# A change to a kernel

A Trainium2 kernel in raw Bass for eight cores. Each change is traced through the code before it is run; then its result is given, and at the end why.

## The inputs

From the reference program:

~~~python
kernel_name = 'mk_cond_seq_d4_seqx_r4_36b2bd'
~~~

The reference program's inputs, by name, type and shape, before any split over the cores:

~~~text
x: float32 [64, 64, 256]
cond_256: float32 [64, 64]
L0_cond_norm_w: float32 [256, 64]
L0_cond_up_w: float32 [2048, 256]
L0_cond_down_w: float32 [256, 1024]
L1_cond_attn_gamma_w: float32 [256, 64]
L1_cond_attn_beta_w: float32 [256, 64]
L1_cond_W_q: float32 [256, 256]
L1_cond_W_k: float32 [256, 256]
L1_cond_W_v: float32 [256, 256]
L1_cond_W_o: float32 [256, 256]
L1_cond_attn_alpha_w: float32 [256, 64]
L1_cond_ffn_gamma_w: float32 [256, 64]
L1_cond_ffn_beta_w: float32 [256, 64]
L1_cond_gate_w: float32 [1024, 256]
L1_cond_hidden_w: float32 [1024, 256]
L1_cond_out_w: float32 [256, 1024]
L1_cond_out_b: float32 [256]
L1_cond_ffn_alpha_w: float32 [256, 64]
L2_cond_weight: float32 [256]
L2_cond_bias: float32 [256]
L2_cond_lin_w: float32 [256, 64]
L2_cond_lin_b: float32 [256]
L3_cond_Wd: float32 [128, 256]
L3_cond_bd: float32 [128]
L3_cond_Wu: float32 [256, 128]
L3_cond_bu: float32 [256]
L3_cond_Wdd: float32 [32768, 64]
L3_cond_bdd: float32 [32768]
L3_cond_Wdu: float32 [32768, 64]
L3_cond_bdu: float32 [32768]
~~~

## The kernel

This version passes the check below. Parts that the changes do not touch are left out, as marked.

~~~python
from contextlib import ExitStack
import numpy as np
import concourse.bass as bass
from concourse import mybir
F32 = mybir.dt.float32
F32R = mybir.dt.float32r
BF16 = mybir.dt.bfloat16
I32 = mybir.dt.int32
ALU = mybir.AluOpType
ACT = mybir.ActivationFunctionType
P = 128
CORES = 8
BATCH, L, D = 64, 64, 256
C = 64
FF = 1024
BN = 128
HEAD = 16
NB = BATCH // CORES
TOK = NB * L
DC = D // P
FC = FF // P
TILES = TOK // P
BLOCKS = 2
BT = TOK // BLOCKS
BS = NB // BLOCKS
QUARTERS = 4
QW = FF // QUARTERS
HYPER = BN * D
PIECE = 2048
CHUNKS = HYPER // PIECE
PAIRS = NB // 2
MAGIC = 1.5 * 2.0 ** 23
RSQRT_SEED = float(0x5F3759DF)
SCORE_SCALE = (HEAD / D) ** 0.5
# ... lines 35 to 44 stand in the diff
def three_pass(tensor, out, stationary, moving, start, stop):
    (s_hi, s_lo), (m_hi, m_lo) = stationary, moving
    tensor.matmul(out, s_hi, m_hi, start=start, stop=False)
    tensor.matmul(out, s_hi, m_lo, start=False, stop=False)
# ... lines 49 to 54 stand in the diff
    out_tiles = out.rearrange("(i p) d -> p i d", p=P)
    with ExitStack() as whole:
        def sem(name):
            return whole.enter_context(nc.semaphore(name))
        def sbuf(name, shape, dtype=F32, stack=whole):
            return stack.enter_context(nc.sbuf_tensor(name, shape, dtype))
        def bank(name):
            return whole.enter_context(nc.psum_tensor(name, [P, 512], F32))
        def shared(pad, *alternatives):
            made = []
            for tensors in alternatives:
                with ExitStack() as s:
                    made.append([sbuf(*t, stack=s) for t in tensors])
            def room(shape, dtype):
                return -(-int(np.prod(shape[1:])) * (2 if dtype == BF16 else 4) // 32) * 32
            sbuf(pad, [P, max(sum(room(*t[1:]) for t in tensors) for tensors in alternatives) // 4])
            return made
# ... lines 72 to 74 left out
        ones_bd = sbuf("ones_bd", [P, 32])
        warm = sbuf("warm", [P, 2])
        cond2 = sbuf("cond2", [P, 32])
# ... lines 78 to 84 stand in the diff
        rstd = sbuf("rstd", [P, TILES])
        newton = sbuf("newton", [P, 3, TILES])
# ... lines 87 to 94 stand in the diff
        y_t = sbuf("y_t", [P, DC, BT])
# ... lines 96 to 111 stand in the diff
            [("ones", [P, P], F32), ("ident_bf", [P, P], BF16),
             ("cond_in", [C, NB], F32), *((n, [P, TILES], F32) for n in ("absmax", "q_step", "q_inv", "y_scale")),
             *((n, [P, 1], F32) for n in ("abs_sum", "w_scale", "w_rec")), ("condw_in", [C, 8 * D], F32), ("ct_rows", [P, 512], F32), ("gelu", [P, 3, QW], F32), ("prod", [P, 2, FF], F32), ("rounded", [P, FF], F32),
             ("quant", [P, 2, FF], BF16), ("q_t", [P, 2, FC, P], BF16), ("wd_q", [P, FC, D], BF16),
# ... lines 116 to 135 stand in the diff
        bank_t = bank("bank_t")
        bank_h = bank("bank_h")
        bank_g = bank("bank_g")
# ... lines 139 to 143 left out
        s_ps = [bank_u0, bank_s]
        d_out = [[bank_o, bank_u0], [bank_p, bank_s]]
        def proj_bank(g, which):
            return (bank_g, bank_u1)[(3 * g + (KEY, QUERY, VALUE).index(which)) % 2]
        ct_ps = bank_s[:, :].rearrange("p (w c j b) -> p w j c b", w=2, c=DC, j=4)[:, :, :, :, 0:NB]
        ct0_ps = bank_p[:, 0:DC * NB].rearrange("p (c b) -> p c b", c=DC)
# ... lines 150 to 169 stand in the diff
        a_up_done, gelu_done, prod_done, absmax_done, small_done, round_done, quant_done = (
            sem("a_" + n) for n in ("up_done", "gelu_done", "prod_done", "absmax_done", "small_done", "round_done", "quant_done"))
        y_scale_made = sem("a_y_scale_made")
        q_turned, qt_made, a_down_done, a_resid_done = sem("q_turned"), sem("qt_made"), sem("a_down_done"), sem("a_resid_done")
        hy_done, hy_made = sem("hy_done"), sem("hy_made")
# ... lines 175 to 188 stand in the diff
        c_yt_made, c_y_turned, c_resid_done = sem("c_yt_made"), sem("c_y_turned"), sem("c_resid_done")
        wd_ld, wu_ld = ([sem(f"{w}_ld{g}") for g in range(BLOCKS)] for w in ("wd", "wu"))
        c_used = sem("c_used")
        wd_made, wu_made, stats_done, stat_step = sem("wd_made"), sem("wu_made"), sem("stats_done"), sem("stat_step")
        d_xn_made, d_turned, d_xt_made, d_xb_made, d_down_done, d_relu_done, d_out_done, d_res_made, stored = (
            sem("d_" + n) for n in ("xn_made", "turned", "xt_made", "xb_made", "down_done", "relu_done", "out_done", "res_made", "stored"))
        def slot_of(piece):
            return ring[:, piece % SLOTS]
        def loaded(piece):
            return ring_ld[piece % SLOTS], 16 * (piece // SLOTS + (piece % SLOTS >= DOWN))
        def norm_index(stage, g):
            return 2 * "BC".index(stage) + g
        with nc.Block() as block:
            @block.sync
            def _(sp):
                def load(piece, source):
                    sp.dma_start(slot_of(piece), source).then_inc(ring_ld[piece % SLOTS], 16)
                def store_chunks(i):
                    sp.wait_ge(hy_made, 2 * i + 2)
                    for j in range(4):
                        rows = adapter[:, 2 * i * PIECE:(2 * i + 2) * PIECE].rearrange("r (k j n) -> r k j n", k=2, j=4)
                        sp.dma_start(rows[:, :, j], hy_out[32 * j:32 * j + 2 * NB, i % 2]).then_inc(hy_st[i % 2], 16)
                def place_values(g):
                    if g == 0:
                        sp.wait_ge(v_zero, 1)
                    sp.wait_ge(v_made, g + 1)
                    for p in range(2):
                        for j in range(2):
                            sp.dma_start(v_bd[j * L:(j + 1) * L, g * BS + p:(g + 1) * BS:2, j].rearrange("p i a b -> p i (a b)"),
                                         v_raw[p * L:(p + 1) * L, :, j * P:(j + 1) * P]).then_inc(v_ld[g], 16)
# ... lines 219 to 225 stand in the diff
                        sp.wait_ge(up_lo_pool, 2)
# ... lines 227 to 234 stand in the diff
                        sp.wait_ge(hy_done, HYPER_PIECE.index(before) + 1)
                    load(piece, w_hyper[k])
                def load_ffn(i):
                    sp.wait_ge(hy_done, HYPER_PIECE.index(FFN_PIECE[i] - SLOTS) + 1)
# ... lines 239 to 250 left out
                for part in range(2):
                    sp.dma_start(cond2[part * C:(part + 1) * C, part * NB:(part + 1) * NB], cond_t).then_inc(cond2_ld, 16)
# ... lines 253 to 255 left out
                load(DOWN, w_down)
# ... lines 257 to 263 stand in the diff
                for k in range(2, 5):
# ... lines 265 to 291 left out
                for g in range(BLOCKS):
                    for part, (w, ld) in enumerate(((wd, wd_ld), (wu, wu_ld))):
                        rows = adapter[part * NB + g * BS:part * NB + (g + 1) * BS].rearrange("b (p f) -> p b f", p=P)
# ... lines 295 to 300 left out
            def _(pool):
# ... lines 302 to 306 left out
                pool.memset(ones[:, :], 1.0).then_inc(ones_made, 1)
                pool.memset(ones_bd[:, :], 0.0).then_inc(bd_ones_made, 1)
                for j in range(2):
                    pool.wait_ge(bd_ones_made, j + 1)
                    pool.memset(ones_bd[j * L:(j + 1) * L, j * HEAD:(j + 1) * HEAD], 1.0).then_inc(bd_ones_made, 1)
# ... lines 312 to 320 stand in the diff
                                       wa_hi[:, q].rearrange("p c f -> p (c f)").bitcast(F32), ALU.subtract).then_inc(up_lo_pool, 1)
                def split_a(t):
                    pool.wait_ge(a_hi_made, t + 1)
# ... lines 324 to 359 stand in the diff
                    pool.tensor_tensor(act_lo[:, m], act_f[:, m % 2], act_hi[:, m].bitcast(F32), ALU.subtract).then_inc(act_lo_made, 1)
                def whole_weights(g, part, half):
                    w, ld, made = ((wd, wd_ld, wd_made), (wu, wu_ld, wu_made))[part]
                    seqs = slice(g * BS + 2 * half, g * BS + 2 * half + 2)
                    pool.wait_ge(ld[g], 16)
# ... lines 365 to 372 stand in the diff
                    if m < 6:
# ... lines 374 to 377 left out
            def _(act):
# ... lines 379 to 396 left out
                def quants_out(t):
                    act.wait_ge(q_turned, t + 1)
                    wait(act, a_down_done, t - 1)
                    act.activation(q_t[:, t % 2], turned_q.rearrange("p (b c) -> p b c", c=P), ACT.Identity).then_inc(qt_made, 1)
                def hyper_out(k):
# ... lines 402 to 411 stand in the diff
                        act.wait_ge(step_done, BASE_STEPS)
# ... lines 413 to 423 stand in the diff
                up_high(0)
# ... lines 425 to 435 left out
                act.wait_ge(*loaded(DOWN))
                act.activation(wd_q[:, :, :].rearrange("p a b -> p (a b)"), slot_of(DOWN), ACT.Abs,
                               accum_out=abs_sum[:, :]).then_inc(abs_made, 1)
                act.wait_ge(ct_rows_done, 1)
# ... lines 440 to 447 stand in the diff
                        act.wait_ge(ct_done, 1)
# ... lines 449 to 451 left out
                    quants_out(t - 1)
# ... lines 453 to 460 stand in the diff
                    gelu_of(t, 3)
                    if t == 2:
                        act.wait_ge(a_resid_done, 2)
# ... lines 464 to 486 stand in the diff
                        act.wait_ge(v_ld[g - 1], 4 * 16)
                    act.activation(v_raw[:, :, :].rearrange("p a b -> p (a b)"), proj_bank(g, VALUE)[:, :], ACT.Identity).then_inc(v_made, 1)
                def exponent(b):
                    act.wait_ge(shift_done, b + 1)
                    act.activation(prob[:, b % 2], prob[:, b % 2], ACT.Exp).then_inc(exp_done, 1)
                def turned_out(b):
# ... lines 493 to 509 stand in the diff
                act.wait_ge(a_resid_done, 3)
# ... lines 511 to 523 stand in the diff
                        squares(3, sq_made)
# ... lines 525 to 530 left out
                    if b == 2:
                        ffn_high(1, 1)
# ... lines 533 to 548 stand in the diff
                    act.wait_ge(c_up_done, M + 1)
                    wait(act, c_prod_done, M - 1)
                    act.activation(silu[:, m % 2], c_u[m % 2][:, 0:BT], ACT.Silu).then_inc(silu_done, 1)
# ... lines 552 to 563 left out
                def relu(T):
                    g, i = divmod(T, 2)
                    tok = slice(i * P, (i + 1) * P)
                    act.wait_ge(d_down_done, T + 1)
                    act.activation(down[:, g, tok], d_low[i][:, 0:P], ACT.Relu, bias=b_down).then_inc(d_relu_done, 1)
                def results_out(T):
                    g, i = divmod(T, 2)
                    act.wait_ge(d_out_done, T + 1)
                    act.activation(result[:, T], d_out[g][i][:, 0:D], ACT.Copy).then_inc(d_res_made, 1)
# ... lines 573 to 589 stand in the diff
                        relu(T)
# ... lines 591 to 593 left out
            def _(dve):
# ... lines 595 to 672 left out
                def normalise(g):
                    for t in (2 * g, 2 * g + 1):
                        dve.tensor_scalar(xn[:, t], X[:, t], rstd[:, t:t + 1], None, ALU.mult).then_inc(n_xn_made, 1)
                def condition(stage, g):
# ... lines 677 to 692 stand in the diff
                    dve.tensor_tensor_reduce(out=xn[:, 2 * g + 1], in0=X[:, 2 * g + 1], in1=X[:, 2 * g + 1], scale=1.0, scalar=0.0,
                                             op0=ALU.mult, op1=ALU.add, accum_out=sumsq[:, 2 * g + 1:2 * g + 2]).then_inc(sq_dve, 1)
# ... lines 695 to 720 left out
                for t in range(TILES):
# ... lines 722 to 752 left out
                    if t == 3:
                        condition("B", 0)
                    if t == 0:
# ... lines 756 to 784 stand in the diff
                    dve.wait_ge(score_done, b + 1)
                    dve.tensor_reduce(row_max, scores, mybir.AxisListType.X, ALU.max).then_inc(max_done, 1)
                    dve.wait_ge(max_done, b + 1)
                    wait(dve, p_turned, b - 1)
                    dve.tensor_tensor(prob[:, b % 2].rearrange("p (a l) -> p a l", l=L), scores,
                                      row_max.unsqueeze(2).to_broadcast([P, 8, L]), ALU.subtract).then_inc(shift_done, 1)
                def attend(p):
# ... lines 792 to 799 stand in the diff
                    wait(dve, b_y_turned, g)
                    dve.tensor_tensor(y_t[:, :, :].rearrange("p c (b l) -> p c b l", l=L),
                                      bank_g[:, :].rearrange("p (c b l) -> p c b l", c=DC, l=L),
# ... lines 803 to 808 left out
                def last_squares(g):
                    t = 2 * g + 1
                    dve.wait_ge(b_resid_done, g + 1)
                    dve.tensor_tensor_reduce(out=xn[:, t], in0=X[:, t], in1=X[:, t], scale=1.0, scalar=0.0,
                                             op0=ALU.mult, op1=ALU.add, accum_out=sumsq[:, t:t + 1]).then_inc(sq_last, 1)
                def block_seed(g):
                    tiles = slice(2 * g, 2 * g + 2)
# ... lines 816 to 831 stand in the diff
                        dve.wait_ge(base_ld, 16)
                        for i in range(2):
                            step(dve.scalar_tensor_tensor(out=base[:, i], in0=base_in[:, 2 * i + 1], scalar=0.1,
                                                          in1=base_in[:, 2 * i], op0=ALU.mult, op1=ALU.add))
                        assert steps[0] == BASE_STEPS
                    if b == 1:
# ... lines 838 to 845 stand in the diff
                        attend((b - 3) // 2)
# ... lines 847 to 849 left out
                for i in range(3):
# ... lines 851 to 857 stand in the diff
                    dve.wait_ge(silu_done, M + 1)
                    wait(dve, act_hi_made, M - 1)
                    wait(dve, act_lo_made, M - 1)
                    dve.tensor_tensor(act_f[:, m % 2], c_u[m % 2][:, BT:2 * BT], silu[:, m % 2], ALU.mult).then_inc(c_prod_done, 1)
# ... lines 862 to 899 left out
                for m in range(FC):
# ... lines 901 to 910 left out
                    if m == 5:
                        rsqrt_step(second)
                        rsqrt_step(second, last=True)
# ... lines 914 to 920 stand in the diff
                        c_scale(0)
# ... lines 922 to 947 left out
            def _(pe):
# ... lines 949 to 1010 left out
                def turn_back():
                    for i in range(2):
                        for c in range(DC):
                            ins = pe.transpose(bank_t[:, i * D + c * P:i * D + (c + 1) * P], y_t[:, c, i * P:(i + 1) * P], ident[:, :])
                    return ins
# ... lines 1016 to 1024 stand in the diff
                    if g == 0:
                        pe.wait_ge(a_h_made, TILES)
                    else:
# ... lines 1028 to 1041 stand in the diff
                        pe.wait_ge(prod_done, QUARTERS * (TILES - 1) + 2)
                    else:
# ... lines 1044 to 1071 stand in the diff
                    wait(pe, pt_made, b)
                    if b == 0:
                        pe.wait_ge(qt_made, TILES)
# ... lines 1075 to 1077 left out
                def attend(b):
# ... lines 1079 to 1090 left out
                    for half in range(2):
                        for pair in range(2):
                            rows = slice(32 * (2 * half + pair), 32 * (2 * half + pair + 1))
                            pe.matmul(o_ps[b // 2 % 2][rows, 1, :, b % 2], ones_bd[:, :], turned[:, :, pair, half * L:(half + 1) * L],
                                      start=True, stop=True)
                    for c in range(DC):
                        for half in range(2):
                            for pair in range(2):
                                rows = slice(32 * (2 * half + pair), 32 * (2 * half + pair + 1))
                                ins = pe.matmul(o_ps[b // 2 % 2][rows, 0, c, b % 2],
                                                v_bd[:, b, :, :, c * 4 + half * 2 + pair].rearrange("p a b -> p (a b)"),
# ... lines 1102 to 1118 stand in the diff
                    if g == 0:
                        pe.wait_ge(n_hg_made, BLOCKS)
                    else:
                        pe.wait_ge(n_hg_made, BLOCKS + 1)
                    turn_back().then_inc(b_y_turned, 1)
                def c_turn(g):
                    pe.wait_ge(n_xn_made, 2 * (norm_index("C", g) + 1))
                    pe.wait_ge(b_resid_done, g + 1)
                    turn_block(g).then_inc(n_turned, 1)
                def c_up(g, m):
# ... lines 1129 to 1137 stand in the diff
                    if M == 1:
                        pe.wait_ge(pt_made, NB)
                    wait(pe, c_prod_done, M - 1)
# ... lines 1141 to 1177 left out
                def d_down(T):
# ... lines 1179 to 1187 left out
                    for s in range(2):
                        tok, here = slice((2 * i + s) * L, (2 * i + s + 1) * L), slice(s * L, (s + 1) * L)
                        for c in range(DC):
                            for half in range(2):
                                cols = slice(c * BN + half * 64, c * BN + (half + 1) * 64)
# ... lines 1193 to 1195 left out
                def d_up(T):
# ... lines 1197 to 1205 left out
                    for c in range(DC + 1):
                        for s in range(2):
                            rows, tok = slice(s * L, (s + 1) * L), slice((2 * i + s) * L, (2 * i + s + 1) * L)
# ... lines 1209 to 1314 left out
def kernel(**inputs):
# ... lines 1316 to 1323 left out
    vectors = np.concatenate([i["L1_cond_out_b"].reshape(DC, P), i["L2_cond_weight"].reshape(DC, P),
# ... lines 1325 to 1331 stand in the diff
    w_attn = np.stack([chunked(w) for w in (wq, wk, wv, i["L1_cond_W_o"].T)], 1).reshape(P, -1)
    w_ffn = np.stack([chunked(i[f"L1_cond_{a}_w"].T).reshape(P, PIECE) for a in ("gate", "hidden", "out")])
    w_hyper = np.concatenate([i["L3_cond_Wdd"].reshape(BN, DC, P, C).transpose(3, 2, 1, 0).reshape(C, HYPER),
# ... lines 1335 to 1338 left out
    shared = {
# ... lines 1340 to 1342 left out
    shared = {k: np.ascontiguousarray(a) for k, a in shared.items()}
    in_maps = []
    for core in range(CORES):
# ... lines 1346 to 1353 left out
    result = run_bass_kernel_spmd(nc, in_maps, core_ids=list(range(CORES)))
    return np.concatenate([result.results[core]["out"].reshape(NB, L, D) for core in range(CORES)])
~~~

## The check

Each version is built for the chip and then run in the instruction-level simulator with its race detector on. The run must end, and the outputs must be finite and agree with the reference within bounds. A version can fail by a data race, a semaphore race, a deadlock, NaN or inf, wrong values, a read of memory that it has not written, or a refusal by the build. The simulator fills memory that was never written with NaN and refuses most reads of bytes that still belong to an earlier tile.

## Change 1, to the kernel above

~~~diff
--- before.py
+++ after.py
@@ -35,10 +35,10 @@
 C_NORM, C_AG, C_AB, C_AA, C_FG, C_FB, C_FA, C_LIN = range(8)
 CT_STEPS, BASE_STEPS = 6, 8
 SLOTS = 4
-UP_01, UP_23, DOWN, ATTN = range(4)
+UP_01, UP_23, DOWN = range(3)
 FFN_AFTER = 7
-HYPER_PIECE = [4 + k + (3 if k >= FFN_AFTER else 0) for k in range(CHUNKS)]
-FFN_PIECE = [4 + FFN_AFTER + i for i in range(3)]
+HYPER_PIECE = [3 + k + (3 if k >= FFN_AFTER else 0) for k in range(CHUNKS)]
+FFN_PIECE = [3 + FFN_AFTER + i for i in range(3)]
 def wait(eng, sem, value):
     if value > 0:
         eng.wait_ge(sem, value)
@@ -49,6 +49,7 @@
     return tensor.matmul(out, s_lo, m_hi, start=False, stop=stop)
 HYPER_AT_A, HYPER_AT_B, HYPER_AT_C = {1: (0,), 2: (1, 2), 3: (3, 4)}, {2: 7, 3: 8, 4: 9, 5: 10, 6: 11, 7: 12}, {1: 15}
 QUERY, KEY, VALUE = range(3)
+KEYS_ACT = 3
 def build(nc, x, cond_t, cond_w, vectors, masks, w_up, w_down, w_attn, w_ffn, w_hyper, w_base, out):
     adapter = nc.dram_tensor("adapter_weights", (2 * NB, HYPER), F32, kind="Internal").ap()
     x_tiles = x.rearrange("(i p) d -> p i d", p=P)
@@ -78,7 +79,7 @@
         vec = sbuf("vec", [P, 11])
         out_b, l2_w, l2_b, lin_b, b_up = (vec[:, 2 * i:2 * i + 2] for i in range(5))
         b_down = vec[:, 10:11]
-        mask = sbuf("mask", [P, 2])
+        mask = sbuf("mask", [P, 6])
         CT = sbuf("CT", [P, 8, DC, NB])
         l2_w2 = sbuf("l2_w2", [P, DC])
         sumsq = sbuf("sumsq", [P, TILES])
@@ -87,8 +88,8 @@
         stats = sbuf("stats", [P, TILES, 6])
         moments = sbuf("moments", [P, TILES, 2])
         base = sbuf("base", [P, 2, D])
-        wb_hi = sbuf("wb_hi", [P, 4, DC, D], F32R)
-        wb_lo = sbuf("wb_lo", [P, 4, DC, D], F32R)
+        wb = sbuf("wb", [P, 4, DC, D])
+        hb = [sbuf(f"hb{g}", [P, DC, BT]) for g in range(BLOCKS)]
         h = sbuf("h", [P, DC, BT])
         h_hi = [sbuf(f"h_hi{g}", [P, DC, BT], F32R) for g in range(BLOCKS)]
         h_lo = [sbuf(f"h_lo{g}", [P, DC, BT], F32R) for g in range(BLOCKS)]
@@ -96,16 +97,14 @@
         v_bd = sbuf("v_bd", [P, NB, 2, HEAD, 8])
         hy_out = sbuf("hy_out", [P, 2, 2, 512])
         recip = sbuf("recip", [P, DC, P])
-        o_norm = sbuf("o_norm", [P, DC, P])
         s_max = sbuf("s_max", [P, 2, 8])
         (ring,), (wd, wu) = shared(
             "ring_pad", [("ring", [P, SLOTS, PIECE], F32)], [("wd", [P, NB, D], F32), ("wu", [P, NB, D], F32)])
-        (wa_hi, wa_lo), (km1_hi, km1_lo, q1_hi, q1_lo, o0_hi, o0_lo, o1_hi, o1_lo) = shared(
+        (wa_hi, wa_lo), (km1, q1, o0, o1) = shared(
             "up_pad",
             [(n, [P, QUARTERS, DC, 2 * QW], F32R) for n in ("wa_hi", "wa_lo")],
-            [(n, [P, 4, DC * BS, L], F32R) for n in ("km1_hi", "km1_lo")]
-            + [(n, [P, DC * BS, 2, L], F32R) for n in ("q1_hi", "q1_lo")]
-            + [(n, [P, DC, BT], F32R) for n in ("o0_hi", "o0_lo", "o1_hi", "o1_lo")])
+            [("km1", [P, 4, DC * BS, L], F32), ("q1", [P, DC * BS, 2, L], F32)]
+            + [(n, [P, DC, BT], F32) for n in ("o0", "o1")])
         (ones, ident_bf, cond_in, absmax, q_step, q_inv, y_scale, abs_sum, w_scale, w_rec,
           condw_in, ct_rows, gelu, prod, rounded, quant, q_t, wd_q, base_in, a_h, a_hi, a_lo), (wc_hi, wc_lo) = shared(
             "ffn_pad",
@@ -116,20 +115,17 @@
              ("base_in", [P, 4, D], F32), ("a_h", [P, 2, DC, P], F32), ("a_hi", [P, 2, DC, P], F32R),
              ("a_lo", [P, 2, DC, P], F32R)],
             [("wc_hi", [P, 3, PIECE], F32R), ("wc_lo", [P, 3, PIECE], F32R)])
-        (km0_hi, km0_lo), (act_hi, act_lo) = shared(
-            "km_pad", [(n, [P, 4, DC * BS, L], F32R) for n in ("km0_hi", "km0_lo")],
+        (km0,), (act_hi, act_lo) = shared(
+            "km_pad", [("km0", [P, 4, DC * BS, L], F32)],
             [(n, [P, FC, BT], F32R) for n in ("act_hi", "act_lo")])
-        (q0_hi, q0_lo, k_hi, k_lo, prob, prob_t, v_raw), (silu, act_f, x_t, x_b, result, down) = shared(
+        (q0, prob, prob_t, v_raw), (silu, act_f, x_t, x_b, result, down) = shared(
             "attn_pad",
-            [(n, [P, DC * BS, 2, L], F32R) for n in ("q0_hi", "q0_lo")]
-            + [(n, [P, DC * BS, L], F32R) for n in ("k_hi", "k_lo")]
+            [("q0", [P, DC * BS, 2, L], F32)]
             + [(n, [P, 2, 512], F32) for n in ("prob", "prob_t")] + [("v_raw", [P, 2, D], F32)],
             [(n, [P, 2, BT], F32) for n in ("silu", "act_f")]
             + [(n, [P, 2, DC, BT], F32) for n in ("x_t", "x_b")]
             + [("result", [P, TILES, D], F32), ("down", [P, 2, BT], F32)])
-        km = [(km0_hi, km0_lo), (km1_hi, km1_lo)]
-        q_parts = [(q0_hi, q0_lo), (q1_hi, q1_lo)]
-        o_parts = [(o0_hi, o0_lo), (o1_hi, o1_lo)]
+        km, q_half, attended = [km0, km1], [q0, q1], [o0, o1]
         bank_u0, bank_u1 = bank("bank_u0"), bank("bank_u1")
         bank_o = bank("bank_o")
         bank_p = bank("bank_p")
@@ -150,20 +146,19 @@
         ya_ps = bank_s[:, 0:D]
         turned_q = bank_p[:, :].bitcast(BF16)
         o_ps = [bank[:, :].rearrange("p (w c s l) -> p w c s l", w=2, c=DC, s=2) for bank in (bank_o, bank_u1)]
-        cond_in_ld, condw_ld, cond2_ld, vec_ld, base_ld = (
-            sem(n) for n in ("cond_in_ld", "condw_ld", "cond2_ld", "vec_ld", "base_ld"))
+        cond_in_ld, condw_ld, cond2_ld, vec_ld, base_ld, wb_ld = (
+            sem(n) for n in ("cond_in_ld", "condw_ld", "cond2_ld", "vec_ld", "base_ld", "wb_ld"))
         x_ld = [sem(f"x_ld{g}") for g in range(BLOCKS)]
         up_ld = [sem(f"up_ld{q}") for q in range(QUARTERS)]
         ring_ld = [sem(f"ring_ld{s}") for s in range(SLOTS)]
-        cond2_zero, ident_made, ones_made, bd_ones_made, v_zero, km_zero = (
-            sem(n) for n in ("cond2_zero", "ident_made", "ones_made", "bd_ones_made", "v_zero", "km_zero"))
+        cond2_zero, ident_made, ones_made, bd_ones_made, v_zero = (
+            sem(n) for n in ("cond2_zero", "ident_made", "ones_made", "bd_ones_made", "v_zero"))
         ct0_done, ct_rows_done, ct_rows_made, ct_done, tanh_made, step_done = (
             sem(n) for n in ("ct0_done", "ct_rows_done", "ct_rows_made", "ct_done", "tanh_made", "step_done"))
         up_hi_made, up_lo_dve, up_lo_pool = sem("up_hi_made"), sem("up_lo_dve"), sem("up_lo_pool")
         abs_made, abs_summed, w_rec_made, wdq_made = (
             sem("abs_made"), sem("abs_summed"), sem("w_rec_made"), sem("wdq_made"))
-        attn_hi_made, attn_lo_made, ffn_hi_made, ffn_lo_made = (
-            sem("attn_hi_made"), sem("attn_lo_made"), sem("ffn_hi_made"), sem("ffn_lo_made"))
+        ffn_hi_made, ffn_lo_made = sem("ffn_hi_made"), sem("ffn_lo_made")
         sq_act, sq_dve, sq_made, sq_last = (sem(n) for n in ("sq_act", "sq_dve", "sq_made", "sq_last"))
         a_xn_made, a_turned, a_h_made, a_hi_made, a_lo_dve, a_lo_pool = (
             sem(n) for n in ("a_xn_made", "a_turned", "a_h_made", "a_hi_made", "a_lo_dve", "a_lo_pool"))
@@ -175,14 +170,12 @@
         hy_st = [sem(f"hy_st{i}") for i in range(2)]
         n_xn_made, n_turned, n_hg_made, n_h_made, n_hi_made, n_lo_made = (
             sem("n_" + n) for n in ("xn_made", "turned", "hg_made", "h_made", "hi_made", "lo_made"))
-        k_done, q_done, v_done, k_hi_made, k_lo_made, q_hi_made, q_lo_made, v_made = (
-            sem("b_" + n) for n in ("k_done", "q_done", "v_done", "k_hi_made", "k_lo_made", "q_hi_made", "q_lo_made", "v_made"))
-        km_hi_placed, km_lo_placed = sem("b_km_hi_placed"), sem("b_km_lo_placed")
+        k_done, q_done, v_done, km_dve, km_act, q_made, v_made = (
+            sem("b_" + n) for n in ("k_done", "q_done", "v_done", "km_dve", "km_act", "q_made", "v_made"))
         v_ld = [sem(f"b_v_ld{g}") for g in range(BLOCKS)]
         score_done, max_done, shift_done, exp_done, p_turned, pt_made, pv_done = (
             sem("b_" + n) for n in ("score_done", "max_done", "shift_done", "exp_done", "p_turned", "pt_made", "pv_done"))
-        recip_done, on_made, o_hi_made, o_lo_made, proj_done = (
-            sem("b_" + n) for n in ("recip_done", "on_made", "o_hi_made", "o_lo_made", "proj_done"))
+        recip_done, on_made, proj_done = sem("b_recip_done"), sem("b_on_made"), sem("b_proj_done")
         b_yt_made, b_y_turned, b_resid_done = sem("b_yt_made"), sem("b_y_turned"), sem("b_resid_done")
         c_up_done, silu_done, c_prod_done, act_hi_made, act_lo_made, c_y_done = (
             sem("c_" + n) for n in ("up_done", "silu_done", "prod_done", "act_hi_made", "act_lo_made", "y_done"))
@@ -219,7 +212,9 @@
                 def load_hyper(k):
                     piece = HYPER_PIECE[k]
                     before = piece - SLOTS
-                    if before == UP_01:
+                    if before < 0:
+                        pass
+                    elif before == UP_01:
                         sp.wait_ge(up_lo_pool, 1)
                         sp.wait_ge(up_lo_dve, 1)
                     elif before == UP_23:
@@ -227,8 +222,6 @@
                         sp.wait_ge(up_lo_dve, 2)
                     elif before == DOWN:
                         sp.wait_ge(wdq_made, 1)
-                    elif before == ATTN:
-                        sp.wait_ge(attn_lo_made, 2)
                     elif before in FFN_PIECE:
                         sp.wait_ge(ffn_lo_made, 2 * (FFN_PIECE.index(before) + 1))
                     else:
@@ -257,7 +250,7 @@
                 sp.dma_start(condw_in[:, D:8 * D], cond_w[:, D:8 * D]).then_inc(condw_ld, 16)
                 sp.dma_start(vec[:, :], vectors).then_inc(vec_ld, 16)
                 sp.dma_start(mask[:, :], masks).then_inc(vec_ld, 16)
-                load(ATTN, w_attn)
+                sp.dma_start(wb[:, :, :, :].rearrange("p a c d -> p (a c d)"), w_attn).then_inc(wb_ld, 16)
                 load_hyper(0)
                 load_hyper(1)
                 sp.dma_start(base_in[:, :, :], w_base).then_inc(base_ld, 16)
@@ -312,9 +305,6 @@
                 pool.wait_ge(bd_ones_made, 3)
                 pool.wait_ge(ident_made, 2)
                 pool.tensor_copy(ident_bf[:, :], ident[:, :]).then_inc(ident_made, 1)
-                def zero_keys(g):
-                    for part in range(2):
-                        pool.memset(km[g][part][:, :, :, :].rearrange("p a b c -> p (a b c)").bitcast(F32), 0.0).then_inc(km_zero, 1)
                 def split_up(q):
                     pool.wait_ge(up_hi_made, q + 1)
                     pool.tensor_tensor(wa_lo[:, q].rearrange("p c f -> p (c f)"), slot_of(q // 2)[:, (q % 2) * 1024:(q % 2 + 1) * 1024],
@@ -324,36 +314,18 @@
                     if t >= 2:
                         pool.wait_ge(a_up_done, QUARTERS * (t - 1))
                     pool.tensor_tensor(a_lo[:, t % 2], a_h[:, t % 2], a_hi[:, t % 2].bitcast(F32), ALU.subtract).then_inc(a_lo_pool, 1)
-                def split_attention(i):
-                    cols = slice(i * 1024, (i + 1) * 1024)
-                    pool.wait_ge(attn_hi_made, i + 1)
-                    pool.tensor_tensor(wb_lo[:, 2 * i:2 * i + 2].rearrange("p a b c -> p (a b c)"), slot_of(ATTN)[:, cols],
-                                       wb_hi[:, 2 * i:2 * i + 2].rearrange("p a b c -> p (a b c)").bitcast(F32),
-                                       ALU.subtract).then_inc(attn_lo_made, 1)
-                def attended_low(p):
-                    g, i = divmod(p, 2)
-                    pool.wait_ge(o_hi_made, p + 1)
-                    pool.tensor_tensor(o_parts[g][1][:, :, i * P:(i + 1) * P], o_norm[:, :, :],
-                                       o_parts[g][0][:, :, i * P:(i + 1) * P].bitcast(F32), ALU.subtract).then_inc(o_lo_made, 1)
                 split_up(0)
                 split_up(3)
                 split_a(1)
-                zero_keys(0)
-                split_attention(0)
                 split_a(2)
-                split_attention(1)
                 pool.memset(v_bd[:, :, :, :, :].rearrange("p a b c d -> p (a b c d)"), 0.0).then_inc(v_zero, 1)
                 split_a(3)
-                pool.wait_ge(a_up_done, QUARTERS * TILES)
-                zero_keys(1)
                 for i in range(3):
                     for half in range(2):
                         cols = slice(half * 1024, (half + 1) * 1024)
                         pool.wait_ge(ffn_hi_made, 2 * i + half + 1)
                         pool.tensor_tensor(wc_lo[:, i, cols], slot_of(FFN_PIECE[i])[:, cols], wc_hi[:, i, cols].bitcast(F32),
                                            ALU.subtract).then_inc(ffn_lo_made, 1)
-                for p in range(PAIRS - 1):
-                    attended_low(p)
                 def act_low(M):
                     m = M % FC
                     pool.wait_ge(act_hi_made, M + 1)
@@ -365,8 +337,6 @@
                     pool.tensor_tensor(w[:, seqs], w[:, seqs], base[:, part].unsqueeze(1).to_broadcast([P, 2, D]),
                                        ALU.add).then_inc(made, 1)
                 for m in range(FC):
-                    if m == 2:
-                        attended_low(3)
                     act_low(m)
                 for m in range(FC):
                     act_low(FC + m)
@@ -402,10 +372,6 @@
                     act.wait_ge(hy_done, k + 1)
                     wait(act, hy_st[k // 2 % 2], 4 * 16 * (k // 4))
                     act.activation(hy_out[:, k // 2 % 2, k % 2], bank_h[:, :], ACT.Copy, scale=0.1).then_inc(hy_made, 1)
-                def attention_high(i):
-                    act.wait_ge(*loaded(ATTN))
-                    act.activation(wb_hi[:, 2 * i:2 * i + 2].rearrange("p a b c -> p (a b c)"), slot_of(ATTN)[:, i * 1024:(i + 1) * 1024],
-                                   ACT.Identity).then_inc(attn_hi_made, 1)
                 def ffn_high(i, half):
                     if i == half == 0:
                         act.wait_ge(a_resid_done, TILES)
@@ -413,11 +379,8 @@
                     act.wait_ge(*loaded(FFN_PIECE[i]))
                     cols = slice(half * 1024, (half + 1) * 1024)
                     act.activation(wc_hi[:, i, cols], slot_of(FFN_PIECE[i])[:, cols], ACT.Identity).then_inc(ffn_hi_made, 1)
-                def norm_high(stage, g):
-                    n = norm_index(stage, g)
-                    act.wait_ge(n_h_made, n + 1)
-                    if stage == "C":
-                        act.wait_ge(v_done, g + 1)
+                def norm_high(g):
+                    act.wait_ge(n_h_made, BLOCKS + g + 1)
                     act.activation(h_hi[g][:, :, :], h[:, :, :], ACT.Identity).then_inc(n_hi_made, 1)
                 act.wait_ge(x_ld[0], 16)
                 squares(0, sq_act)
@@ -440,8 +403,6 @@
                 act.activation(ct_rows[:, :], bank_s[:, :], ACT.Identity).then_inc(ct_rows_made, 1)
                 for t in range(1, TILES):
                     gelu_of(t, 0)
-                    if t == 1:
-                        attention_high(0)
                     gelu_of(t, 1)
                     if t == 1:
                         act.wait_ge(vec_ld, 32)
@@ -453,8 +414,6 @@
                     if t + 1 < TILES:
                         a_high(t + 1)
                     hyper_out(HYPER_AT_A[t][0])
-                    if t == 1:
-                        attention_high(1)
                     if t == 2:
                         act.wait_ge(a_resid_done, 1)
                         squares(0, sq_made)
@@ -464,23 +423,16 @@
                         squares(1, sq_made)
                         hyper_out(2)
                     if t == 3:
-                        norm_high("B", 0)
                         hyper_out(4)
                 def keys_out(g):
                     act.wait_ge(k_done, g + 1)
-                    wait(act, km_hi_placed, 4 * g)
-                    act.activation(k_hi[:, :, :].rearrange("p a b -> p (a b)"), proj_bank(g, KEY)[:, :], ACT.Identity).then_inc(k_hi_made, 1)
-                def place_keys_low(g):
-                    act.wait_ge(k_lo_made, g + 1)
-                    act.wait_ge(km_zero, 2 * g + 2)
-                    for j in range(4):
-                        rows = slice(32 * j, 32 * (j + 1))
-                        act.activation(km[g][1][rows, j], k_lo[rows], ACT.Identity).then_inc(km_lo_placed, 1)
+                    act.activation(km[g][:, KEYS_ACT].rearrange("p a b -> p (a b)"), proj_bank(g, KEY)[:, :], ACT.Identity,
+                                   scale=mask[:, 2 + KEYS_ACT:3 + KEYS_ACT]).then_inc(km_act, 1)
                 def queries_out(g):
                     act.wait_ge(q_done, g + 1)
                     for half in range(2):
-                        act.activation(q_parts[g][0][:, :, half], proj_bank(g, QUERY)[:, :].rearrange("p (a l) -> p a l", l=L),
-                                       ACT.Identity, scale=mask[:, half:half + 1]).then_inc(q_hi_made, 1)
+                        act.activation(q_half[g][:, :, half], proj_bank(g, QUERY)[:, :].rearrange("p (a l) -> p a l", l=L),
+                                       ACT.Identity, scale=mask[:, half:half + 1]).then_inc(q_made, 1)
                 def values_out(g):
                     act.wait_ge(v_done, g + 1)
                     if g:
@@ -493,17 +445,12 @@
                     act.wait_ge(p_turned, b + 1)
                     wait(act, pv_done, b - 1)
                     act.activation(prob_t[:, b % 2], bank_p[:, :], ACT.Identity).then_inc(pt_made, 1)
-                def attended_high(p):
-                    g, i = divmod(p, 2)
-                    act.wait_ge(on_made, p + 1)
-                    act.activation(o_parts[g][0][:, :, i * P:(i + 1) * P], o_norm[:, :, :], ACT.Identity).then_inc(o_hi_made, 1)
                 def squares_b(g):
                     act.wait_ge(b_resid_done, g + 1)
                     squares(2 * g, sq_made)
                 keys_out(0)
                 hyper_out(5)
                 queries_out(0)
-                place_keys_low(0)
                 quants_out(3)
                 values_out(0)
                 hyper_out(6)
@@ -511,13 +458,10 @@
                 squares(2, sq_made)
                 act.activation(warm[:, 1:2], ones_bd[:, 0:1], ACT.Exp)
                 for b in range(NB):
-                    if b == 2:
-                        norm_high("B", 1)
                     if b == 3:
                         keys_out(1)
                         ffn_high(2, 1)
                         queries_out(1)
-                        place_keys_low(1)
                     exponent(b)
                     if b == 0:
                         act.wait_ge(a_resid_done, 4)
@@ -533,16 +477,13 @@
                         ffn_high(2, 0)
                     if b == 3:
                         values_out(1)
-                        attended_high(0)
-                    if b == 5:
-                        attended_high(1)
                     if b == 7:
                         squares_b(0)
                     if b in HYPER_AT_B:
                         hyper_out(HYPER_AT_B[b])
                 turned_out(7)
                 hyper_out(13)
-                norm_high("C", 0)
+                norm_high(0)
                 hyper_out(14)
                 def silu_of(g, m):
                     M = g * FC + m
@@ -573,17 +514,13 @@
                 for g in range(BLOCKS):
                     for m in range(FC):
                         silu_of(g, m)
-                        if g == 0 and m == 2:
-                            attended_high(3)
                         act_high(g, m)
-                        if g == 0 and m == 0:
-                            attended_high(2)
                         if g == 0 and m in HYPER_AT_C:
                             hyper_out(HYPER_AT_C[m])
                         if g == 0 and m == 4:
                             squares_b(1)
                         if g == 0 and m == 6:
-                            norm_high("C", 1)
+                            norm_high(1)
                 for g in range(BLOCKS):
                     bias_up(g)
                     for T in (2 * g, 2 * g + 1):
@@ -677,16 +614,17 @@
                     n = norm_index(stage, g)
                     gamma, beta = (C_AG, C_AB) if stage == "B" else (C_FG, C_FB)
                     seqs = slice(g * BS, (g + 1) * BS)
-                    h4 = h[:, :, :].rearrange("p c (b l) -> p c b l", l=L)
+                    h4 = (hb[g] if stage == "B" else h)[:, :, :].rearrange("p c (b l) -> p c b l", l=L)
                     dve.wait_ge(n_turned, n + 1)
-                    wait(dve, n_hi_made, n)
+                    if stage == "C":
+                        wait(dve, n_hi_made, g)
                     dve.tensor_tensor(h4, bank_t[:, :].rearrange("p (c b l) -> p c b l", c=DC, l=L),
                                       CT[:, gamma, :, seqs].unsqueeze(3).to_broadcast([P, DC, BS, L]), ALU.mult).then_inc(n_hg_made, 1)
                     dve.wait_ge(n_hg_made, n + 1)
                     dve.tensor_tensor(h4, h4, CT[:, beta, :, seqs].unsqueeze(3).to_broadcast([P, DC, BS, L]),
                                       ALU.add).then_inc(n_h_made, 1)
-                def condition_low(stage, g):
-                    dve.wait_ge(n_hi_made, norm_index(stage, g) + 1)
+                def condition_low(g):
+                    dve.wait_ge(n_hi_made, g + 1)
                     dve.tensor_tensor(h_lo[g][:, :, :], h[:, :, :], h_hi[g][:, :, :].bitcast(F32), ALU.subtract).then_inc(n_lo_made, 1)
                 def first_squares(g):
                     dve.wait_ge(x_ld[g], 16)
@@ -756,29 +694,16 @@
                         quantise(0)
                     if t >= 2:
                         a_residual(t - 1)
-                    if t == 3:
-                        condition_low("B", 0)
                     if t >= 1:
                         quantise(t)
                     if t == 1:
                         a_residual(0)
-                def keys_low(g):
-                    dve.wait_ge(k_hi_made, g + 1)
-                    wait(dve, km_lo_placed, 4 * g)
-                    dve.tensor_tensor(k_lo[:, :, :].rearrange("p a b -> p (a b)"), proj_bank(g, KEY)[:, :],
-                                      k_hi[:, :, :].rearrange("p a b -> p (a b)").bitcast(F32), ALU.subtract).then_inc(k_lo_made, 1)
-                def place_keys(g):
-                    dve.wait_ge(k_hi_made, g + 1)
-                    dve.wait_ge(km_zero, 2 * g + 2)
+                def keys_out(g):
+                    dve.wait_ge(k_done, g + 1)
                     for j in range(4):
-                        rows = slice(32 * j, 32 * (j + 1))
-                        dve.tensor_copy(km[g][0][rows, j], k_hi[rows]).then_inc(km_hi_placed, 1)
-                def queries_low(g):
-                    for half in range(2):
-                        dve.wait_ge(q_hi_made, 2 * g + 2)
-                        dve.scalar_tensor_tensor(out=q_parts[g][1][:, :, half], in0=proj_bank(g, QUERY)[:, :].rearrange("p (a l) -> p a l", l=L),
-                                                 scalar=mask[:, half:half + 1], in1=q_parts[g][0][:, :, half].bitcast(F32),
-                                                 op0=ALU.mult, op1=ALU.subtract).then_inc(q_lo_made, 1)
+                        if j != KEYS_ACT:
+                            dve.tensor_scalar(km[g][:, j].rearrange("p a b -> p (a b)"), proj_bank(g, KEY)[:, :],
+                                              mask[:, 2 + j:3 + j], None, ALU.mult).then_inc(km_dve, 1)
                 def shift(b):
                     scores = s_ps[b % 2][:, :].rearrange("p (a l) -> p a l", l=L)
                     row_max = s_max[:, b % 2]
@@ -792,8 +717,8 @@
                     dve.wait_ge(pv_done, 2 * p + 2)
                     dve.reciprocal(recip[:, :, :], o_ps[p % 2][:, 1].rearrange("p c s l -> p c (s l)")).then_inc(recip_done, 1)
                     dve.wait_ge(recip_done, p + 1)
-                    wait(dve, o_lo_made, p)
-                    dve.tensor_tensor(o_norm[:, :, :], o_ps[p % 2][:, 0].rearrange("p c s l -> p c (s l)"), recip[:, :, :],
+                    g, i = divmod(p, 2)
+                    dve.tensor_tensor(attended[g][:, :, i * P:(i + 1) * P], o_ps[p % 2][:, 0].rearrange("p c s l -> p c (s l)"), recip[:, :, :],
                                       ALU.mult).then_inc(on_made, 1)
                 def b_scale(g):
                     dve.wait_ge(proj_done, g + 1)
@@ -816,16 +741,13 @@
                     dve.wait_ge(sq_made, TILES + g + 1)
                     dve.wait_ge(sq_last, g + 1)
                     rsqrt_seed(sumsq[:, tiles], tiles, 1.0 / D, 1e-6)
-                keys_low(0)
-                place_keys(0)
-                queries_low(0)
+                dve.wait_ge(vec_ld, 32)
+                keys_out(0)
                 for b in range(NB):
                     if b == 2:
                         condition("B", 1)
                     if b == 3:
-                        keys_low(1)
-                        place_keys(1)
-                        queries_low(1)
+                        keys_out(1)
                     shift(b)
                     if b == 0:
                         a_residual(3)
@@ -838,8 +760,6 @@
                         dve.wait_ge(sq_made, 4)
                         rsqrt(sumsq[:, 2:4], slice(2, 4), 1.0 / D, 1e-6)
                         normalise(1)
-                    if b == 2:
-                        condition_low("B", 1)
                     if b == 6:
                         b_scale(0)
                     if b in (3, 5):
@@ -851,7 +771,7 @@
                     rsqrt_step(slice(0, 2), last=(i == 2))
                 normalise(0)
                 condition("C", 0)
-                condition_low("C", 0)
+                condition_low(0)
                 attend(2)
                 def activate(g, m):
                     M = g * FC + m
@@ -914,7 +834,7 @@
                         normalise(1)
                     if m == 6:
                         condition("C", 1)
-                        condition_low("C", 1)
+                        condition_low(1)
                 for m in range(FC):
                     activate(1, m)
                     if m == 1:
@@ -1016,9 +936,8 @@
                 def project(g, which):
                     for o in range(DC):
                         for c in range(DC):
-                            ins = three_pass(pe, proj_bank(g, which)[:, o * BT:(o + 1) * BT],
-                                             (wb_hi[:, which, c, o * P:(o + 1) * P], wb_lo[:, which, c, o * P:(o + 1) * P]),
-                                             (h_hi[g][:, c], h_lo[g][:, c]), c == 0, c == DC - 1)
+                            ins = pe.matmul(proj_bank(g, which)[:, o * BT:(o + 1) * BT], wb[:, which, c, o * P:(o + 1) * P],
+                                            hb[g][:, c], start=(c == 0), stop=(c == DC - 1))
                     return ins
                 def b_turn(g):
                     pe.wait_ge(n_xn_made, 2 * (norm_index("B", g) + 1))
@@ -1028,14 +947,12 @@
                         pe.wait_ge(n_hg_made, 1)
                     turn_block(g).then_inc(n_turned, 1)
                 def keys(g):
-                    n = norm_index("B", g)
-                    pe.wait_ge(n_hi_made, n + 1)
-                    pe.wait_ge(n_lo_made, n + 1)
+                    pe.wait_ge(n_h_made, norm_index("B", g) + 1)
                     if g == 0:
-                        pe.wait_ge(attn_lo_made, 2)
+                        pe.wait_ge(wb_ld, 16)
                         pe.wait_ge(w_rec_made, 1)
                     else:
-                        pe.wait_ge(q_lo_made, 2)
+                        pe.wait_ge(q_made, 2)
                     project(g, KEY).then_inc(k_done, 1)
                 def queries(g):
                     if g == 0:
@@ -1044,28 +961,28 @@
                         pe.wait_ge(v_made, 1)
                     project(g, QUERY).then_inc(q_done, 1)
                 def values(g):
-                    pe.wait_ge(k_lo_made, g + 1)
+                    pe.wait_ge(km_act, g + 1)
+                    pe.wait_ge(km_dve, 3 * (g + 1))
                     for i in range(2):
                         for c in range(DC):
                             tok = slice(i * P, (i + 1) * P)
-                            ins = three_pass(pe, proj_bank(g, VALUE)[:, i * D:(i + 1) * D], (h_hi[g][:, c, tok], h_lo[g][:, c, tok]),
-                                             (wb_hi[:, 2, c], wb_lo[:, 2, c]), c == 0, c == DC - 1)
+                            ins = pe.matmul(proj_bank(g, VALUE)[:, i * D:(i + 1) * D], hb[g][:, c, tok], wb[:, VALUE, c],
+                                            start=(c == 0), stop=(c == DC - 1))
                     ins.then_inc(v_done, 1)
                 def score(b):
                     g, s = divmod(b, BS)
                     if s == 0:
-                        pe.wait_ge(q_lo_made, 2 * g + 2)
-                        pe.wait_ge(km_hi_placed, 4 * (g + 1))
-                        pe.wait_ge(km_lo_placed, 4 * (g + 1))
+                        pe.wait_ge(q_made, 2 * g + 2)
+                        pe.wait_ge(km_dve, 3 * (g + 1))
+                        pe.wait_ge(km_act, g + 1)
                     if b == 0:
                         pe.wait_ge(prod_done, QUARTERS * TILES)
                     if b == 1:
                         pe.wait_ge(a_resid_done, TILES)
                     wait(pe, shift_done, b - 1)
                     for c in range(DC):
-                        ins = three_pass(pe, s_ps[b % 2][:, c * 256:(c + 1) * 256],
-                                         [m[:, c * BS + s].rearrange("p a b -> p (a b)") for m in q_parts[g]],
-                                         [m[:, :, c * BS + s] for m in km[g]], True, True)
+                        ins = pe.matmul(s_ps[b % 2][:, c * 256:(c + 1) * 256], q_half[g][:, c * BS + s].rearrange("p a b -> p (a b)"),
+                                        km[g][:, :, c * BS + s], start=True, stop=True)
                     ins.then_inc(score_done, 1)
                 def turn_probs(b):
                     pe.wait_ge(exp_done, b + 1)
@@ -1102,17 +1019,15 @@
                                                 turned[:, c, pair, half * L:(half + 1) * L], start=True, stop=True)
                     ins.then_inc(pv_done, 1)
                 def b_out(g):
-                    pe.wait_ge(o_hi_made, 2 * (g + 1))
-                    pe.wait_ge(o_lo_made, 2 * (g + 1))
+                    pe.wait_ge(on_made, 2 * (g + 1))
                     if g == 0:
-                        pe.wait_ge(q_lo_made, 2 * BLOCKS)
+                        pe.wait_ge(q_made, 2 * BLOCKS)
                     else:
                         pe.wait_ge(b_yt_made, 1)
                     for o in range(DC):
                         for c in range(DC):
-                            ins = three_pass(pe, bank_g[:, o * BT:(o + 1) * BT],
-                                             (wb_hi[:, 3, c, o * P:(o + 1) * P], wb_lo[:, 3, c, o * P:(o + 1) * P]),
-                                             [part[:, c] for part in o_parts[g]], c == 0, c == DC - 1)
+                            ins = pe.matmul(bank_g[:, o * BT:(o + 1) * BT], wb[:, 3, c, o * P:(o + 1) * P],
+                                            attended[g][:, c], start=(c == 0), stop=(c == DC - 1))
                     ins.then_inc(proj_done, 1)
                 def b_turn_back(g):
                     pe.wait_ge(b_yt_made, g + 1)
@@ -1129,9 +1044,8 @@
                     M = g * FC + m
                     cols = slice(m * P, (m + 1) * P)
                     if m == 0:
-                        n = norm_index("C", g)
-                        pe.wait_ge(n_hi_made, n + 1)
-                        pe.wait_ge(n_lo_made, n + 1)
+                        pe.wait_ge(n_hi_made, g + 1)
+                        pe.wait_ge(n_lo_made, g + 1)
                     if M == 0:
                         pe.wait_ge(ffn_lo_made, 4)
                         pe.wait_ge(shift_done, NB)
@@ -1325,7 +1239,8 @@
                               i["L2_cond_bias"].reshape(DC, P), i["L2_cond_lin_b"].reshape(DC, P),
                               i["L3_cond_bu"].reshape(DC, P), i["L3_cond_bd"].reshape(1, P)]).T
     row = np.arange(P)
-    masks = np.stack([(row % 32 // HEAD == half) * SCORE_SCALE for half in range(2)], 1).astype(np.float32)
+    masks = np.stack([(row % 32 // HEAD == half) * SCORE_SCALE for half in range(2)]
+                     + [row // 32 == j for j in range(4)], 1).astype(np.float32)
     w_up = i["L0_cond_up_w"].T.reshape(DC, P, 2, QUARTERS, QW).transpose(3, 1, 0, 2, 4).reshape(QUARTERS, P, DC * 2 * QW)
     wq, wk = (i[f"L1_cond_W_{a}"].T.reshape(D, 2, 2, 4, HEAD).transpose(0, 1, 3, 2, 4).reshape(D, D) for a in "qk")
     wv = i["L1_cond_W_v"].T.reshape(D, 8, 2, HEAD).transpose(0, 2, 3, 1).reshape(D, D)
~~~

### Trace

1. The diff, hunk by hunk.
- Ring constants: `ATTN` goes, so `HYPER_PIECE` and `FFN_PIECE` shift by one.
- `KEYS_ACT = 3`; `mask` grows to `[P, 6]`.
- `wb_hi/wb_lo` become fp32 `wb`; `hb[g]` is new; `o_norm` goes.
- Pads: `km1, q1, o0, o1` over `wa_hi`; `km0` over `act_hi`; `q0, prob, prob_t, v_raw` over the later tensors.
- Semaphores: `wb_ld`, `km_dve`, `km_act`, `q_made` are new; the hi/lo ones for attention go.
- SP: `load_hyper` gets `before < 0`; `w_attn` goes to `wb`.
- Pool: `zero_keys`, `split_attention`, `attended_low` go.
- ACT: `attention_high`, B's `norm_high`, `place_keys_low`, `attended_high` go; `keys_out` writes one masked copy.
- DVE: `condition` writes `hb[g]` in stage B; `keys_out` writes three masked copies; `attend` writes `attended`.
- PE: projections and scores become single fp32 matmuls with new waits.
- Host: four block masks are added.

2. Ring. `HYPER_PIECE` is now 3,4,5,6,7,8,9, then 13 to 21; `FFN_PIECE` is 10,11,12. For k=0, before=-1 and slot 3 is fresh. k=1 replaces piece 0 and waits `up_lo_pool` 1 and `up_lo_dve` 1. k=2 replaces piece 1, with both at 2. k=3 waits `wdq_made`. k=4 has before=3, so `hy_done` 1. k=7 has before=9, so `hy_done` 7. k=8 has before=10, so `ffn_lo_made` 2. The last, piece 21, has before=17 (k=11), so `hy_done` 12. FFN loads replace 6,7,8 (k=3,4,5).
Does `loaded` still count right? Pieces 0 and 1 come under `up_ld`. Piece 3 gives 16*(0+1)=16, its slot's first increment. Piece 7 gives 32. Piece 4 gives 16 on slot 0. The arithmetic closes.

3. `wb`: its DMA increments `wb_ld` by 16, and `keys(0)` has `pe.wait_ge(wb_ld, 16)`. All other readers of `wb` are later on PE. The 2048 words per partition match the former ring piece.

4. `up_pad`. `wa_hi` is 16384 bytes. `km1` (8192), `q1` (4096), `o0` and `o1` (2048 each) fill exactly that. Is `wa_hi` still being read when `attended[0]` is written? DVE's `attend(0)` follows `pv_done` 2, which PE raises after the stage A matmuls. The Trainium skill's TensorE page says matmuls complete in program order. `km1` and `q1` follow `k_done` 2 and `q_done` 2, also after the stage A matmuls. Pool's and DVE's splits of `wa` precede the PE reads. Dropping Pool's `a_up_done` wait is harmless here.

5. `km_pad`: `km0` is last read by `score(3)`; `act_hi` is written in stage C, after `shift_done` 8 and so `score_done` 8. `attn_pad`: `silu` and `act_f` cover the 4096 bytes of `q0`, also dead after `score(3)`. `x_t` covers `prob` and `x_b` covers `prob_t`, both stage D writes, after `pt_made` 8 and the attention matmuls. `result` begins on `v_raw`, which the placing DMAs read; the wait on `v_ld` in PE's `attend` is in left-out lines and untouched by the diff. The new pad layouts show no overlap in time.

6. Stage B normalisation. `condition("B", g)` writes `hb[g]`, and `keys(g)` waits `n_h_made` g+1. Counts of `n_h_made` run B0=1, B1=2, C0=3, C1=4, and `norm_high(g)` waits 2+g+1. `n_hi_made` now runs 1,2 in stage C only; `c_up` waits g+1 and `condition("C",1)` waits 1 before rewriting `h`. `condition_low(0)` reads `h` earlier, and the `n_turned` 4 that `condition("C",1)` waits for is raised by PE after `c_up` waited `n_lo_made` 1. `h_hi[g]` no longer has stage B readers, so losing the `v_done` wait is sound.

7. Mask data. Columns 2 to 5 are 1 on rows 32j to 32j+31 and 0 elsewhere, which replaces the zeroed background with key*0. ACT has waited `vec_ld` 32 at t==1, and DVE adds `dve.wait_ge(vec_ld, 32)`. Keys are finite, so the products are zeros. The declaration of the `masks` tensor is left out.

8. Key bank. `proj_bank(0, KEY)` is (0)%2, `bank_g`; `proj_bank(1, KEY)` is 3%2, `bank_u1`. PE raises `k_done`. ACT: `act.wait_ge(k_done, g + 1)`, then reads `proj_bank(g, KEY)[:, :]`, all 128 partitions. DVE: `dve.wait_ge(k_done, g + 1)`, then three `tensor_scalar` reads of the same 512 columns.
Does anything place ACT's read before or after DVE's? ACT increments `km_act`, whose printed waiters are in PE's `values` and `score`. DVE increments `km_dve`, which likewise only PE waits for. Neither engine waits for the other. At g=0, k_done=1 releases both; at g=1 both reach `keys_out(1)` at b==3, before `exponent(3)` and `shift(3)`, and k_done=2 releases both.
The removed code had `dve.wait_ge(k_hi_made, g + 1)` before DVE's read, so the bank had one reader at a time. `queries_low` likewise waited 2g+2 for both halves, i.e. until ACT had finished with the bank.
The Trainium skill's PSUM page states that two engines on one bank and quadrant at once collide, ScalarE read against VectorE read included, with mostly wrong data. The bytes themselves are only read, so it is a bank conflict and not an ordinary write race.

9. PE's reuse of the banks. `values(g)` writes the KEY bank after `km_act` g+1 and `km_dve` 3(g+1): 1 and 3, then 2 and 6. `keys(1)` writes `bank_u1` after `q_made` 2, the reads of QUERY 0. `queries(1)` writes `bank_g` after `v_made` 1. `b_out(0)` writes `bank_g` after `q_made` 4. These close.

10. Attention output. `attend(p)` writes disjoint halves of `o0` or `o1`; `b_out(g)` waits `on_made` 2(g+1), 2 then 4. `recip` is rewritten after its reader, and DVE passes waits in between that cover the read, as `max_done` 5 in `shift(4)` does before `attend(1)`.

11. Matmul shapes. Projection N=256, values [128]x[256], scores out 256 columns with moving `[4, 64]`; all fit a bank, both sides fp32. Each group ends before the next `start=True` in its bank. Precision does not fall against three passes.

12. Deadlock. `keys(1)` needs `n_h_made` 2 (DVE at b==2) and `q_made` 2 (before the loop), both ahead of the b==3 waits. Hyper 0 needs nothing, and hyper 3 needs `wdq_made`. No cycle is visible in printed lines.

13. Weighing. Ring, pads, counts and values close. The one open place is step 8: two engines, released by the same semaphore value, read one whole PSUM bank with no order between them, first at `keys_out(0)` and again at `keys_out(1)`. The missing order holds on every schedule; the remaining doubt is whether the detector counts two reads of a bank as a conflict. The forecast is a PSUM bank conflict between ACT and DVE on `bank_g`.

Verdict before the run: it fails with a data race (chance of passing: 39 in 100).

### Result

The version failed with a data race.

~~~text
PsumBankConflict: PSUM bank conflict (core 0): DVE READ(bank_g) and the earlier Activation READ(bank_g) both use PSUM bank 6, partitions 0-31, and nothing orders them: the earlier instruction is Activation instruction #42 and engine DVE is only synchronized with Activation instructions through #40.
Prior Instruction I-366 : ACT Activation wait:S[b_k_done]>=1 out=[dt.float32@km0_set+1536:[[2048, 128], [1, 512]]] in=[dt.float32@bank_g_set:[[512, 128], [1, 512]], 0, dt.float32@mask_set+5:[[6, 128], [1, 1]], 0] func=ActivationFunctionType.Identity  update:S[b_km_act]++1
Current Instruction I-841 : DVE TensorScalarPtr wait:S[b_k_done]>=1 out=[dt.float32@km0_set:[[2048, 128], [1, 512]]] in=[dt.float32@bank_g_set:[[512, 128], [1, 512]], dt.float32@mask_set+2:[[6, 128], [1, 1]]] op0=AluOpType.mult reverse0=False op1=AluOpType.bypass reverse1=False apply_transpose=False is_tensor_scalar_addr=False is_scalar_tensor_tensor=False is_tensor_tensor_scan=False negate_second_output=False  update:S[b_km_dve]++1
~~~

## Trying a fix

Step 8 found this fault. Activation #42 (`b_km_act`) and the DVE `TensorScalarPtr` (`b_km_dve`) both start on `b_k_done` 1 and read `bank_g`. DVE must wait for `km_act` g+1, which also implies `k_done` and covers `bank_u1` at g=1.

~~~diff
--- before.py
+++ after.py
@@ -700,5 +700,5 @@
                         a_residual(0)
                 def keys_out(g):
-                    dve.wait_ge(k_done, g + 1)
+                    dve.wait_ge(km_act, g + 1)
                     for j in range(4):
                         if j != KEYS_ACT:
~~~

ACT's `keys_out(g)` is its only `km_act` increment, so counts 1 and 2 release DVE after ACT has read the bank, and the PE writes are ordered through ACT. The removed code made DVE wait on ACT at the same two places, so a cycle is unlikely: at b==3 ACT needs only `shift_done` up to 3 beforehand. The remaining risk is a second fault in left-out waits around `bank_u1` or the pads. Chance of passing: 84 in 100.

The patched version passed the check.

The run confirms that one wait orders both engines' reads at g=0 and g=1; the patched version was not run on a chip. It cures the fault with no more order than needed and keeps the split, giving up the overlap of ACT's copy with DVE's. The forecast's "ACT needs only `shift_done` up to 3 beforehand" is false: `act.wait_ge(a_resid_done, 4)` at b==0 also comes first. Its remark on left-out waits was a guess.

## Why change 1 failed

The rule is on the PSUM page of the Trainium skill: two engines on one bank and quadrant at once collide, reads against reads included. Before the change, `keys_low` began with `dve.wait_ge(k_hi_made, g + 1)`, which put ACT's copy first. A chip would be harmed when the reads overlap: the page gives `PSUM_COLLISION` and mostly wrong data for colliding readers. This kernel on a chip: not run.

The trace in hindsight. The forecast was right. Step 8 decided it, with the right cause, bank and missing wait; step 13 named `bank_g` at `keys_out(0)`, as the message does.

The result settles the doubt in step 13: the checker does count two reads of one bank as a conflict. Steps 5 and 7 rested partly on left-out lines (the `v_ld` wait in PE's `attend`, the `masks` declaration); the patched version leaves both as they were and passed. The same pair at g=1, on `bank_u1`, is not in the message, but the code gives it the same missing order, and the patched line serves both calls.

To carry over. When a PSUM evacuation is split between ScalarE and VectorE, check that waits order the two engines' reads wherever they touch the same bank and 32-partition quadrant; a shared producer semaphore releases both at once, and reads alone can collide there.
